# A change to a kernel

A Trainium2 kernel in raw Bass. Each change is traced through the code before it is run; then its result is given, and at the end why.

## The inputs

The reference program's inputs, by name, type and shape:

~~~text
x: float32 [6250, 256]
src: int32 [100000]
dst: int32 [100000]
edge_weight: float32 [100000]
L0_gnn_eps: float32 [1]
L0_gnn_W1: float32 [256, 256]
L0_gnn_b1: float32 [256]
L0_gnn_g1: float32 [256]
L0_gnn_be1: float32 [256]
L0_gnn_W2: float32 [256, 256]
L0_gnn_b2: float32 [256]
L0_gnn_g2: float32 [256]
L0_gnn_be2: float32 [256]
L0_ffn_Wr: float32 [256, 8]
L0_ffn_br: float32 [8]
L0_ffn_ln_g: float32 [8, 256]
L0_ffn_ln_b: float32 [8, 256]
L0_ffn_W1: float32 [8, 256, 1024]
L0_ffn_b1: float32 [8, 1024]
L0_ffn_W2: float32 [8, 1024, 256]
L0_ffn_b2: float32 [8, 256]
L1_gnn_c1_w1: float32 [256, 256]
L1_gnn_c1_b1: float32 [256]
L1_gnn_c1_w2: float32 [256, 256]
L1_gnn_c1_b2: float32 [256]
L1_gnn_c1_g: float32 [256]
L1_gnn_c1_b: float32 [256]
L1_gnn_bn1_g: float32 [256]
L1_gnn_bn1_b: float32 [256]
L1_gnn_c2_w1: float32 [256, 256]
L1_gnn_c2_b1: float32 [256]
L1_gnn_c2_w2: float32 [256, 256]
L1_gnn_c2_b2: float32 [256]
L1_gnn_c2_g: float32 [256]
L1_gnn_c2_b: float32 [256]
L1_gnn_bn2_g: float32 [256]
L1_gnn_bn2_b: float32 [256]
L1_ffn_sW1: float32 [256, 256]
L1_ffn_sb1: float32 [256]
L1_ffn_sW2: float32 [256, 128]
L1_ffn_sb2: float32 [128]
L1_ffn_sW3: float32 [128, 256]
L1_ffn_sb3: float32 [256]
L1_ffn_eW1: float32 [4, 256, 128]
L1_ffn_eb1: float32 [4, 128]
L1_ffn_eW2: float32 [4, 128, 64]
L1_ffn_eb2: float32 [4, 64]
L1_ffn_eW3: float32 [4, 64, 256]
L1_ffn_eb3: float32 [4, 256]
L1_ffn_gW: float32 [256, 4]
L1_ffn_gb: float32 [4]
~~~

## The kernel

This version passes the check below. Parts that the changes do not touch are left out, as marked.

~~~python
from contextlib import ExitStack
import numpy as np
import concourse.bass as bass
from concourse import mybir
F32 = mybir.dt.float32
I32 = mybir.dt.int32
I16 = mybir.dt.int16
BF16 = mybir.dt.bfloat16
ALU = mybir.AluOpType
ACT = mybir.ActivationFunctionType
AX = mybir.AxisListType
P = 128
N = 6250
D = 256
KD = D // P
NB = 50
FULL = N // P
REST = N - FULL * P
BLK = 2 * P
NJ = NB // 2
LAST = N - (NJ - 1) * BLK
EDGES = 100000
SRC, DST, WEIGHT = range(3)
EPT = 784
G = 4
NG = EPT // G
GE = G * P
GR = NG // 2
RING = 7
LEAD = 3
UN = 6
LR = RG = 3
COPIES = 3
MSG = LR * G * D
X_PART = 16
PROW = 6 * 2 * GE + 17 * D
SUM_ROWS = NB * P + P
ZERO = 17 * D
# ... lines 39 to 50 left out
def take(eng, sem, n=1):
    eng.wait_ge(sem, n)
    eng.sem_inc(sem, -n)
def chain(eng, ins, sem):
    ins.then_inc(sem, 1)
    take(eng, sem)
# ... lines 57 to 61 left out
        def sb(what, shape, dt=F32):
            return ctx.enter_context(nc.sbuf_tensor(f"{tag}_{what}", shape, dt))
        def sem(what):
            used.append(nc.alloc_semaphore(f"{tag}_{what}"))
            return used[-1]
# ... lines 67 to 70 left out
def flat(t):
    return t[:].rearrange("p a b -> p (a b)")
def carve(area, start, shape):
    size = int(np.prod(shape))
    v = area[:, start:start + size]
    if len(shape) == 2:
        v = v.rearrange("p (a b) -> p a b", b=shape[1])
    if len(shape) == 3:
        v = v.rearrange("p (a b c) -> p a b c", b=shape[1], c=shape[2])
    return v
# ... lines 81 to 83 left out
def prepare(nc, c, a):
    def run(block, sb, sem):
        af = flat(c.A)
# ... lines 87 to 91 left out
        at = 3 * size + ZERO
        turned = [af[0:GR, at + i * size:at + (i + 1) * size] for i in range(3)]
# ... lines 94 to 102 left out
        list_turned, list_copied = sem("list_turned"), sem("list_copied")
        range_ready, range_spread = sem("range_ready"), sem("range_spread")
        half_ready, half_out, zero_made, blank = sem("half_ready"), sem("half_out"), sem("zero_made"), sem("blank")
        def load_x(eng, lo, hi, part):
            eng.dma_start(c.X[:, lo:hi, :], a["x"][lo * P:hi * P, :].rearrange("(t p) d -> p t d", p=P)).then_inc(c.x_in[part], 16)
        @block.sync
        def _(sp):
            full = EDGES // GE
            even = (full - GR) // 16 * 16
            for i in order:
                sp.dma_start(raw[i][0:GR, 0:GE], a[names[i]][0:GR * GE].rearrange("(r e) -> r e", e=GE)).then_inc(edges_in[i], 16)
            for n, i in enumerate(order):
                e = a[names[i]]
                sp.wait_ge(pads, n + 1)
                sp.dma_start(raw[i][0:even, GE:2 * GE],
                             e[GR * GE:(GR + even) * GE].rearrange("(r e) -> r e", e=GE)).then_inc(edges_in[i], 16)
                sp.dma_start(raw[i][even:full - GR, GE:2 * GE],
                             e[(GR + even) * GE:full * GE].rearrange("(r e) -> r e", e=GE)).then_inc(edges_in[i], 16)
                sp.dma_start(raw[i][full - GR:full - GR + 1, GE:GE + EDGES % GE],
                             e[full * GE:EDGES].rearrange("(r e) -> r e", r=1)).then_inc(edges_in[i], 16)
            sp.dma_start(c.eps[:], a["L0_gnn_eps"][None, :].to_broadcast([P, 1])).then_inc(c.eps_in, 16)
# ... lines 124 to 136 left out
        @block.scalar
        def _(act):
            act.wait_ge(zero_made, 1)
# ... lines 140 to 148 stand in the diff
            pool.memset(c.upper[:], 1.0).then_inc(made, 1)
            pool.memset(c.ones[:], 1.0).then_inc(made, 1)
            pool.memset(zero[:], 0.0).then_inc(zero_made, 1)
# ... lines 152 to 154 left out
            pool.affine_select(out=c.ident[:], in_=c.ident[:], compare_op=ALU.not_equal, fill=1.0,
# ... lines 156 to 167 left out
            for lo, hi in ((0, 96), (96, REST)):
                pool.dma_start(c.X[lo:hi, FULL, :], a["x"][FULL * P + lo:FULL * P + hi, :]).then_inc(c.x_in[3], 16)
            pool.wait_ge(consts, 5)
        @block.tensor
        def _(pe):
            pe.wait_ge(consts, 1)
            for n, i in enumerate(order):
                pe.wait_ge(floats, n + 1)
                for h in range(2):
# ... lines 177 to 179 left out
                    mm.then_inc(list_turned, 1)
# ... lines 181 to 184 left out
        def _(dve):
            tt, ts = dve.tensor_tensor, dve.tensor_scalar
            dve.memset(raw[DST][:, GE:2 * GE], N - 1).then_inc(pads, 1)
            dve.memset(raw[SRC][:, GE:2 * GE], 0).then_inc(v, 1)
# ... lines 189 to 235 left out
            ts(other, row_of, -1.0, spare[:, 0:1], ALU.mult, ALU.add).then_inc(v, 1)
            dve.wait_ge(range_spread, 1)
            dve.tensor_copy(c.dst_ranges[:], c.ps[6][:, 0:NG * 2]).then_inc(v, 1)
            ts(first_node[:], first, float(P), None, ALU.mult).then_inc(v, 1)
# ... lines 240 to 242 left out
def load_w(eng, c, slot, w_dram):
    eng.dma_start(c.w[slot][:], w_dram.rearrange("(k p) n -> p k n", p=P)).then_inc(c.w_in[slot], 16)
def lanes_of(c, h):
    return flat(c.T)[:, MSG:MSG + LR * GE // 2].bitcast(I16).rearrange("p (h e) -> p h e", h=LR)[:, h % LR, :]
def load_lane(eng, c, g, h):
    eng.dma_start(lanes_of(c, h), c.src_dram[bass.ds(g * GE, GE)][None, :].to_broadcast([P, GE])).then_inc(c.lane_in[h], 16)
def scattered_sum(nc, c, a):
    LOOPS, TAIL = NG // UN, NG % UN
    NS = UN * G
    assert NS % COPIES == 0 and UN % 2 == 0 and UN % LR == 0
    def run(block, sb, sem):
        tf = flat(c.T)
        msg = carve(tf, 0, (LR * G, D))
        at = MSG + LR * GE // 2
# ... lines 257 to 263 left out
        goal, idx = sb("goal", [P, LR, G]), sb("idx", [P, LR, G], I32)
        rest = sb("rest", [P, G])
        out, mix = [c.ps[0:2], c.ps[2:4]], c.ps[4:7]
        rings = lambda name: [sem(f"{name}{h}") for h in range(LR)]
        three = lambda name: [sem(f"{name}{s}") for s in range(3)]
        v, small = sem("v"), sem("small")
# ... lines 270 to 272 left out
        fetched, out_free = pair(sem, "fetched"), pair(sem, "out_free")
        msg_ready, msg_free = rings("msg_ready"), rings("msg_free")
        added = [sem(f"added{n}") for n in range(NS)]
# ... lines 276 to 281 stand in the diff
            for t in tiles:
                act.activation(c.X[:, t, :], c.X[:, t, :], ACT.Identity, bias=minus_mean[:, t:t + 1]).then_inc(centred, 1)
        def tiles_of(eng, g):
            _, (lo, hi) = nc.values_load_multi_w_load_instructions(
                c.dst_ranges[0:1, bass.ds(g * 2, 2)], engines=[eng], min_val=0, max_val=FULL + 1,
                skip_runtime_bounds_check_because=CLAMPED)
# ... lines 288 to 297 stand in the diff
            for g in range((LOOPS - 1) * UN, NG):
                if g + 1 < NG:
                    ahead_of((g + 1) // UN, (g + 1) % UN)
                now(g // UN, g % UN)
        @block.sync
        def _(sp):
            def lane(i, h):
                take(sp, lane_free[h % LR])
# ... lines 306 to 310 left out
            with sp.Fori(1, LOOPS) as i:
                for h in range(UN):
                    lane(i, h)
            for h in range(TAIL):
                lane(LOOPS, h)
            sp.wait_ge(cols, 1)
            for lo, w, at in ((0, KD, 0), (KD * E8, KD, KD), (2 * KD * E8, KH, 2 * KD)):
                sp.dma_start(c.expert_dram[:, :, at:at + w].rearrange("e p w -> p e w"),
                             c.pcol[:, P + lo:P + lo + E8 * w].rearrange("p (e w) -> p e w", w=w)).then_inc(record_out, 16)
# ... lines 320 to 341 stand in the diff
            for h in range(TAIL):
                add_rows(LOOPS, h)
            for n in range(NS):
                pool.wait_ge(added[n], 16 * (LOOPS + (n < TAIL * G)))
        @block.scalar
        def _(act):
# ... lines 348 to 354 left out
            def ahead_of(i, h):
                lo, _ = tiles_of(mybir.EngineType.Activation, i * UN + h)
                scale_mix(lo, h % 2)
            def now(i, h):
                s, r = h % 2, h % LR
                lo, hi = tiles_of(mybir.EngineType.Activation, i * UN + h)
                with act.If(lo + 1 < hi):
                    with act.Fori(lo + 1, hi) as b:
                        scale_mix(within(b), 2)
                take(act, msg_free[r], G)
                take(act, goal_ready[r])
                act.copy(idx[:, r, :], goal[:, r, :])
                take(act, fetched[s])
                for q in range(2):
                    ins = act.activation(msg[:, r * G + q * 2:r * G + q * 2 + 2, :].rearrange("p j d -> p (j d)"), out[s][q][:], ACT.Copy)
                chain(act, ins, small)
# ... lines 371 to 376 stand in the diff
            centre(act, late_act)
            root(act, go, done, c.rstd)
            for s in range(3):
                act.sem_inc(coef_free[s], 1)
            for r in range(LR - 1):
                act.sem_inc(msg_free[r], G)
# ... lines 383 to 389 stand in the diff
                take(pe, pick_ready[s])
                take(pe, mix_free[s])
                for j in range(G):
                    mm = pe.matmul(mix[s][:, j * P:(j + 1) * P], picks[s][:, j, :], same[h % LR][:, j, :], start=True, stop=True)
# ... lines 394 to 400 left out
            def ahead_of(i, h):
                mix_picks(h, h % 2)
            def now(i, h):
                s = h % 2
                lo, hi = tiles_of(mybir.EngineType.PE, i * UN + h)
                take(pe, out_free[s])
                rows_of(lo, s, s, True)
                with pe.If(lo + 1 < hi):
                    with pe.Fori(lo + 1, hi) as b:
                        mix_picks(h, 2)
                        rows_of(within(b), s, 2, False)
                pe.matmul(out[s][1][0:32, 2 * D - 1:2 * D], c.blank[:], c.blank[:, 0:1], start=False, stop=True,
                          skip_group_check=True).then_inc(fetched[s], 1)
# ... lines 414 to 420 stand in the diff
            def lane_firsts(i, h):
                g, r = i * UN + h, h % LR
# ... lines 423 to 425 left out
                for j in range(G):
                    ins = dve.scalar_tensor_tensor(same[r][:, j, :], lane[:, j * P:(j + 1) * P], c.edges[:, SRC, bass.ds(g * G + j, 1)],
# ... lines 428 to 432 left out
                tt(goal[:, r, :], moved[:], c.row_of[:, bass.ds(g * G, G)], ALU.add).then_inc(goal_ready[r], 1)
            def pick(g, s, key):
                take(dve, pick_free[s])
                for j in range(G):
                    ins = ts(picks[s][:, j, :], c.iota[:], key(j), c.edges[:, WEIGHT, bass.ds(g * G + j, 1)], ALU.is_equal, ALU.mult)
                ins.then_inc(pick_ready[s], 1)
            def ahead_of(i, h):
                lane_firsts(i, h)
                g = i * UN + h
                pick(g, h % 2, lambda j: c.edges[:, DST, bass.ds(g * G + j, 1)])
            def now(i, h):
                g = i * UN + h
                lo, hi = tiles_of(mybir.EngineType.DVE, g)
                with dve.If(lo + 1 < hi):
                    with dve.Fori(lo + 1, hi) as b:
                        skip = nc.s_assert_within(b - lo, 1, FULL, skip_runtime_bounds_check_because=CLAMPED)
                        chain(dve, ts(rest[:], c.edges[:, DST, bass.ds(g * G, G)], c.first[:, bass.ds(skip, 1)], None, ALU.subtract), v)
                        pick(g, 2, lambda j: rest[:, j:j + 1])
# ... lines 451 to 466 left out
            def statistics():
                for part, n in ((0, X_PART // 4), (1, X_PART // 4), (2, (FULL - 2 * X_PART) // 4), (3, 2)):
                    dve.wait_ge(c.x_in[part], 16 * n)
                    if part == 1:
                        means(early, 0)
                means(late, 1)
                for t in late:
                    if t not in late_act:
                        ts(c.X[:, t, :], c.X[:, t, :], minus_mean[:, t:t + 1], None, ALU.add).then_inc(centred, 1)
                finish_stats(dve, go, done, c, v)
# ... lines 477 to 485 stand in the diff
def begin_stats(dve, act_go, c, v, at):
    st, mean, var, rstd = c.st[:, at], c.mean[:, at], c.var[:, at], c.rstd[:, at]
# ... lines 488 to 493 left out
    dve.tensor_scalar(rstd, var, EPS, None, ALU.add).then_inc(act_go, 1)
def finish_roots(dve, act_done, c, v, at):
    rstd = c.rstd[:, at]
# ... lines 497 to 499 left out
def finish_stats(dve, act_go, act_done, c, v, at=slice(0, NB)):
    begin_stats(dve, act_go, c, v, at)
    finish_roots(dve, act_done, c, v, at)
def norm_block(act, c, out, j):
    for q in range(2):
        t = j * 2 + q
        ins = act.activation(out[:, q, :], tile_at(c.X, t), ACT.Identity,
# ... lines 507 to 514 left out
def segment_sum(nc, c, edges, take_from, add_to, ranges, next_slot, next_w):
    def run(block, sb, sem):
        free = flat(c.A)
        msg = carve(free, 0, (RING * G, D))
        hot = carve(free, RING * G * D, (3, G, P))
        idx, edge = sb("idx", [P, RING, G], I32), sb("edge", [P, RING, 3, G])
# ... lines 521 to 543 left out
        def _(act):
# ... lines 545 to 548 left out
            def scale(q, h):
                act.wait_ge(landed[h], q * (16 * G) + 16 * G)
                for j in range(G):
                    m = msg[:, h * G + j, :]
                    ins = act.activation(m, m, ACT.Identity, scale=edge[:, h, WEIGHT, j:j + 1])
# ... lines 554 to 640 left out
def pair(sem, name):
    return [sem(f"{name}{s}") for s in range(2)]
# ... lines 643 to 645 left out
    at = c.pat[name][0] + skip
    return c.pcol[:, at:at + n]
def turn_to_cols(pe, c, row, turn):
    for s in range(2):
        for k in range(KD):
            mm = pe.transpose(turn[:, k * BLK + s * P:k * BLK + (s + 1) * P], row[:, s, k * P:(k + 1) * P], c.ident[:])
    return mm
def store_cols(act, c, j, src, bias):
    for m in range(KD):
        ins = act.activation(c.T[:, m, bass.ds(j * BLK, BLK)], src[:, m * BLK:(m + 1) * BLK], ACT.Identity,
                             bias=bias[:, m:m + 1])
    return ins
def apply_affine(act, c, out, src, func):
    for m in range(KD):
        ins = act.activation(out[:, m, :], src[:, m, :], func, bias=c.affine[:, 1, m:m + 1], scale=c.affine[:, 0, m:m + 1])
# ... lines 661 to 667 left out
def stats_blocks(dve, c, stats, stored):
    def one(j, n):
        take(dve, stored)
        for m in range(KD):
            ins = dve.bn_stats(stats[:, m, bass.ds(j, 1), :].rearrange("p a s -> p (a s)"), c.T[:, m, bass.ds(j * BLK, n)])
# ... lines 673 to 686 left out
def summed_product(nc, c, w, w_ready, bias, gamma, beta):
    CH = 2
    NC = -(-NJ // CH)
    RC = 4 if COPIES == 3 else 3
# ... lines 691 to 697 stand in the diff
        row_ready, row_free = pair(sem, "row_ready"), pair(sem, "row_free")
        part_in, part_free = ([sem(f"{n}{r}") for r in range(RC)] for n in ("part_in", "part_free"))
        turned, in_t, prod, out_free = pair(sem, "turned"), sem("in_t"), pair(sem, "prod"), pair(sem, "out_free")
        def part_of(j):
            return part[j // CH % RC][:, :, j % CH * 2 * D:(j % CH + 1) * 2 * D]
        @block.sync
        def _(sp):
            def load(n):
                tiles = min(2 * CH, NB - n * 2 * CH)
                for k in range(COPIES):
                    sp.dma_start(part[n % RC][:, k, 0:tiles * D],
                                 c.sum_dram[k][0:NB * P, :].rearrange("(p t) d -> p (t d)", t=NB)[:, n * 2 * CH * D:(n * 2 * CH + tiles) * D]
                                 ).then_inc(part_in[n % RC], 16)
            load(0)
            for n in range(1, NC):
                if n >= RC:
                    take(sp, part_free[n % RC])
                load(n)
        @block.scalar
        def _(act):
            def copy(j):
# ... lines 719 to 726 stand in the diff
                take(act, prod[s])
                chain(act, store_cols(act, c, j, out[s], bias), kept)
                act.sem_inc(out_free[s], 1)
                act.sem_inc(stored, 1)
            copy(0)
            for j in range(NJ):
                if j + 1 < NJ:
                    copy(j + 1)
                store(j)
            root_affine(act, c, go, done)
# ... lines 737 to 750 stand in the diff
                take(pe, out_free[s])
                product_cols(pe, w, cols_block(c, j), out[s]).then_inc(prod[s], 1)
# ... lines 753 to 756 left out
                    turn_sum(j + 1)
                product(j)
# ... lines 759 to 780 stand in the diff
                if j + 2 < NJ:
                    add_up(j + 2)
                if j >= 1:
                    stat(j - 1, BLK)
# ... lines 785 to 787 left out
def aggregate_product(nc, c, w, w_ready, bias, gamma, beta):
    def run(block, sb, sem):
# ... lines 790 to 792 left out
        prod, out_free = pair(sem, "prod"), pair(sem, "out_free")
# ... lines 794 to 819 left out
def norm_product(nc, c, w, w_ready, bias, gamma, beta):
    def run(block, sb, sem):
# ... lines 822 to 840 left out
        def _(dve):
            stat = stats_blocks(dve, c, stats, stored)
            def store(j, s, n=BLK):
                take(dve, prod[s])
                for m in range(KD):
                    ins = dve.tensor_scalar(c.T[:, m, bass.ds(j * BLK, BLK)], out[s][:, m * BLK:(m + 1) * BLK],
# ... lines 847 to 881 left out
        turn = c.ps[0:2]
        ready, free, turned, v = pair(sem, "ready"), pair(sem, "free"), pair(sem, "turned"), sem("v")
# ... lines 884 to 930 left out
        row = [sb(f"row{s}", [P, 2, D]) for s in range(2)]
        rows = c.A
        turn, out = c.ps[0:2], c.ps[2:4]
        w_in, v, go, done, kept, stored = (sem(n) for n in ("w_in", "v", "go", "done", "kept", "stored"))
        h_out, stats_ready, row_free = sem("h_out"), sem("stats_ready"), pair(sem, "row_free")
        row_ready, turned, col_ready, col_free = (pair(sem, n) for n in ("row_ready", "turned", "col_ready", "col_free"))
        prod, out_free, added = pair(sem, "prod"), pair(sem, "out_free"), sem("added")
# ... lines 938 to 983 left out
            def copy(s):
                take(dve, turned[s])
                take(dve, col_free[s])
                dve.sem_inc(row_free[s], 1)
                dve.tensor_copy(col[s][:], turn[s][:].rearrange("p (k n) -> p k n", k=KD)).then_inc(col_ready[s], 1)
# ... lines 989 to 1017 left out
        wr, br = sb("wr", [P, KD, ne]), sb("br", [P, ne])
        row = [sb(f"row{s}", [P, 2, D]) for s in range(2)]
# ... lines 1020 to 1022 left out
        logit, prob, eid, cand, pick1, pick2 = (carve(work, i * n3, (NB, ne)) for i in range(6))
        small = [carve(work, 6 * n3 + i * NB, (NB,)) for i in range(12)]
        top, total, p1, p2, first, q1, q2 = small[:7]
        tot, cum, cum2, pos = (carve(work, 3600 + i * n3, (NB, ne)) for i in range(4))
        turn, lg = c.ps[0:2], c.ps[2:4]
        w_in, v, go, done, mlp_in = (sem(n) for n in ("w_in", "v", "go", "done", "mlp_in"))
        row_ready, turned, col_ready, col_free, lg_ready = (pair(sem, n) for n in ("row_ready", "turned", "col_ready", "col_free", "lg_ready"))
# ... lines 1030 to 1035 left out
        idx = sb("idx", [P, NB, 2]) if moe else None
# ... lines 1037 to 1153 left out
            def copy(s):
                take(dve, turned[s])
                dve.sem_inc(row_free[s], 1)
                if not moe:
                    take(dve, col_free[s])
                chain(dve, dve.tensor_copy(col[s][:], turn[s][:].rearrange("p (k n) -> p k n", k=KD)), v)
                dve.sem_inc(col_ready[s], 1)
                if not moe:
                    dve.sem_inc(in_t, 1)
# ... lines 1163 to 1284 left out
        tf, af = flat(c.T), flat(c.A)
# ... lines 1286 to 1296 left out
        turn, ph, py = c.ps[0], c.ps[1:3], c.ps[3:5]
# ... lines 1298 to 1301 left out
        turned, xe_ready, h_ready, g_ready, y_read = (sem(n) for n in ("turned", "xe_ready", "h_ready", "g_ready", "y_read"))
# ... lines 1303 to 1428 left out
def combine_message(nc, c, w, w_ready, b_dram):
    PARTS = ((0, 6), (6, 16), (16, 26), (26, 38), (38, 50))
    WIDE = 12
    def run(block, sb, sem):
# ... lines 1433 to 1437 left out
        row = [sb(f"row{s}", [P, 2, D]) for s in range(2)]
        turn, out = c.ps[0:2], c.ps[2:4]
        b_in, v, go, done, stored, h_out = (sem(n) for n in ("b_in", "v", "go", "done", "stored", "h_out"))
        y_in, y_free, stats_ready = pair(sem, "y_in"), pair(sem, "y_free"), [sem(f"stats_ready{n}") for n in range(len(PARTS))]
        row_ready, turned, col_ready, row_free, col_free = (pair(sem, n) for n in ("row_ready", "turned", "col_ready", "row_free", "col_free"))
# ... lines 1443 to 1542 left out
        def _(dve):
# ... lines 1544 to 1547 left out
            for n, (lo, hi) in enumerate(PARTS):
                r = n % 2
                take(dve, y_in[r], 32)
                for k in range(2):
                    for t in range(lo, hi):
                        ins = dve.scalar_tensor_tensor(c.X[:, t, :], y[r][:, k, (t - lo) * D:(t - lo + 1) * D], c.pick[:, t, k:k + 1],
# ... lines 1554 to 1568 left out
def mlp_weights(c, a):
    af = flat(c.A)
# ... lines 1571 to 1580 left out
TAIL_PARTS = ((0, 4), (4, 9), (9, 15), (15, 23), (23, NJ))
# ... lines 1582 to 1589 left out
def last_rows_and_mlp(nc, c, a, out_dram):
    ne, W = EN, 2 * max(hi - lo for lo, hi in TAIL_PARTS)
    def run(block, sb, sem):
        af = flat(c.A)
        loads, (sw1, sw2, sw3, ew1, ew2, ew3) = mlp_weights(c, a)
        bias3 = [carve(af, 2816 + e * D, (D,)) for e in range(EN + 1)]
        lists = [sb(f"lists{s}", [ne, BLK])[:] for s in range(2)]
        h1, e1 = carve(af, 4096, (KD, BLK)), carve(af, 4608, (EN, BLK))
        h2, e2 = carve(af, 5632, (BLK,)), carve(af, 6144, (EP, BLK))
        sum_ = [carve(af, 7424 + s * 2 * D, (2, D)) for s in range(2)]
        row = [carve(af, 8448 + s * 2 * D, (2, D)) for s in range(2)]
        col = [carve(af, 9472 + s * KD * BLK, (KD, BLK)) for s in range(2)]
        logit = carve(af, 10496, (NB, ne))
        prob, cand, pick1, pick2, eid = (carve(af, 6656 + i * W * ne, (W, ne)) for i in range(5))
        small = [carve(af, 7000 + i * W, (W,)) for i in range(7)]
# ... lines 1605 to 1613 stand in the diff
        go, done, normed = sem("go"), sem("done"), sem("normed")
        row_ready, row_free = pair(sem, "row_ready"), pair(sem, "row_free")
        back, x_ready = pair(sem, "back"), pair(sem, "x_ready")
        lg_ready, list_ready, list_turned, list_read = (sem(n) for n in ("lg_ready", "list_ready", "list_turned", "list_read"))
# ... lines 1618 to 1624 left out
        last = len(TAIL_PARTS) - 1
        @block.sync
        def _(sp):
            sp.dma_start(wr[:], a["L1_ffn_gW"].rearrange("(k p) n -> p k n", p=P)).then_inc(w_in, 16)
            sp.dma_start(br[:], a["L1_ffn_gb"][None, :].to_broadcast([P, ne])).then_inc(w_in, 16)
            for view, source in loads:
                sp.dma_start(view, source).then_inc(mlp_in, 16)
            for e in range(EN):
                sp.dma_start(bias3[e], a["L1_ffn_eb3"][e:e + 1, :].to_broadcast([P, D])).then_inc(bias_in, 16)
            sp.dma_start(bias3[EN], a["L1_ffn_sb3"][None, :].to_broadcast([P, D])).then_inc(bias_in, 16)
            for j in range(NJ - 1):
                sp.wait_ge(stored, j + 1)
                sp.dma_start(out_dram[j * BLK:(j + 1) * BLK, :].rearrange("(t p) d -> p t d", p=P),
                             c.X[:, j * 2:j * 2 + 2, :]).then_inc(written, 16)
            sp.wait_ge(stored, NJ)
            for lo, hi in ((0, 96), (96, REST)):
                sp.dma_start(out_dram[FULL * P + lo:FULL * P + hi, :], c.X[lo:hi, FULL, :]).then_inc(written, 16)
# ... lines 1642 to 1645 left out
        def _(pool):
            pool.iota(eid, pattern=[[0, W], [1, ne]], base=0, channel_multiplier=0,
                      allow_small_or_imprecise_dtypes=True).then_inc(made, 1)
            def normalise(blocks):
                for b in blocks:
# ... lines 1651 to 1655 left out
                    for q in range(2):
                        t = b * 2 + q
                        ins = pool.tensor_scalar(row[b % 2][:, q, :], c.X[:, t, :], c.rstd[:, t:t + 1], c.shift[:, t:t + 1],
                                                 ALU.mult, ALU.add)
                    ins.then_inc(row_ready[b % 2], 1)
# ... lines 1661 to 1664 left out
                return [steps(at)[1] for at in POINTS if steps(at)[0] == "turn"]
# ... lines 1666 to 1676 left out
        def _(act):
            def rows_ahead(b):
                if b is None:
                    return
                s = b % 2
                if b >= 2:
                    take(act, sum_free[s])
                norm_block(act, c, sum_[s], b).then_inc(residual_ready[s], 1)
# ... lines 1685 to 1690 stand in the diff
                    act.sem_inc(row_free[b % 2], 1)
                    act.copy(cols_block(c, b), turn_at(b)[:].rearrange("p (k n) -> p k n", k=KD)).then_inc(x_ready[b % 2], 1)
                if kind == "logits":
                    take(act, lg_ready)
                    act.copy(lists[b % 2], lg_at(b)).then_inc(list_ready, 1)
            def part_root(p):
                lo, hi = TAIL_PARTS[p]
                root(act, go, done, c.rstd[:, lo * 2:hi * 2])
# ... lines 1699 to 1705 left out
            def upper():
# ... lines 1707 to 1710 left out
                for i in range(EN):
                    ins = act.activation(e1[:, i, :], up[1 + i // 2][:, i % 2 * BLK:(i % 2 + 1) * BLK], ACT.Relu, bias=e[:, i:i + 1])
                ins.then_inc(up_done, 1)
            def lower():
# ... lines 1715 to 1718 left out
                act.activation(h2, low[0][:, 0:BLK], ACT.Relu, bias=b).then_inc(low_done, 1)
            def spread_gates(j):
                for n, (lo, hi) in enumerate(TAIL_PARTS):
                    if lo == j:
                        act.wait_ge(gated, n + 1)
                act.copy(gate_rows.rearrange("p q (e h) -> p q e h", h=EH2),
                         c.gate[:, j * 2:j * 2 + 2, 0:ne][:, :, :, None].to_broadcast([P, 2, ne, EH2])).then_inc(gate_spread, 1)
# ... lines 1726 to 1744 stand in the diff
                for j in range(lo, hi):
                    i = j - lo
                    adds, steps = tail_slot(p, i)
                    ahead_adds, _ = tail_slot(p, i + 1) if j + 1 < hi else tail_slot(p + 1, 0)
                    topping = i == hi - lo - 1 and p < last
                    w = 2 * (TAIL_PARTS[p + 1][1] - TAIL_PARTS[p + 1][0]) if p < last else 0
# ... lines 1751 to 1755 left out
                    step(*steps("A"))
# ... lines 1757 to 1764 left out
                    step(*steps("D"))
# ... lines 1766 to 1768 left out
        def _(pe):
            def rows_back(b):
                if b is None:
                    return
                s = b % 2
                take(pe, cols_ready[s])
                take(pe, six_free)
                for q in range(2):
                    for k in range(KD):
                        mm = pe.transpose(six[:, q * D + k * P:q * D + (k + 1) * P], col[s][:, k, q * P:(q + 1) * P], c.ident[:])
                mm.then_inc(turned, 1)
            def step(kind, b):
                if kind == "turn":
                    take(pe, row_ready[b % 2])
                    if b > head:
                        take(pe, list_read)
                    turn_to_cols(pe, c, row[b % 2], turn_at(b)).then_inc(back[b % 2], 1)
                if kind == "logits":
                    take(pe, x_ready[b % 2])
                    for k in range(KD):
# ... lines 1789 to 1799 stand in the diff
                for m in range(KD):
                    for k in range(KD):
                        pe.matmul(up[0][:, m * BLK:(m + 1) * BLK], sw1[:, k, m * P:(m + 1) * P], x[:, k, :],
                                  start=(k == 0), stop=(k == KD - 1))
# ... lines 1804 to 1834 left out
                if q == 1:
                    mm.then_inc(res_ready, 1)
# ... lines 1837 to 1855 stand in the diff
                    adds, steps = tail_slot(p, j - lo)
                    if j + 1 < NJ:
                        upper_shared(j + 1)
                    gates_wide()
                    rows_back(adds("A"))
                    step(*steps("A"))
# ... lines 1862 to 1871 left out
                    step(*steps("D"))
        @block.vector
        def _(dve):
            tt = dve.tensor_tensor
            top, total, p1, p2, first, q1, q2 = small
            def rows_added(b):
                if b is None:
                    return
                s, x = b % 2, c.X[:, b * 2:b * 2 + 2, :]
                take(dve, residual_ready[s])
                take(dve, turned)
                dve.sem_inc(cols_free[s], 1)
                chain(dve, tt(sum_[s][:], sum_[s][:], six[:].rearrange("p (t d) -> p t d", t=2), ALU.add), v_dve)
                dve.sem_inc(six_free, 1)
                chain(dve, dve.scalar_tensor_tensor(x, sum_[s][:], 0.0, x, ALU.max, ALU.add), v_dve)
                dve.sem_inc(sum_free[s], 1)
                for q in range(2):
                    stat_tile(dve, c, b * 2 + q)
            def step(kind, b):
                if kind == "list":
                    take(dve, list_turned)
                    chain(dve, tt(logit[:, b * 2:b * 2 + 2, :], list_at(b).rearrange("p (t e) -> p t e", e=ne),
                                  br[:][:, None, :].to_broadcast([P, 2, ne]), ALU.add), v_dve)
                    dve.sem_inc(list_read, 1)
            def sums(p):
                lo, hi = TAIL_PARTS[p]
                dve.drain().then_inc(v_dve, 1)
                take(dve, v_dve)
                begin_stats(dve, go, c, v_dve, slice(lo * 2, hi * 2))
            def roots(p):
                lo, hi = TAIL_PARTS[p]
                finish_roots(dve, done, c, v_dve, slice(lo * 2, hi * 2))
                dve.sem_inc(normed, 1)
            def maxima(p):
                lo, hi = TAIL_PARTS[p]
                w = 2 * (hi - lo)
                here = logit[:, lo * 2:hi * 2, :]
                chain(dve, dve.tensor_reduce(top[:, 0:w], here, AX.X, ALU.max), v_dve)
                tt(prob[:, 0:w, :], here, bcast(top[:, 0:w], ne), ALU.subtract).then_inc(exp_go, 1)
            def choices(p):
# ... lines 1912 to 1926 left out
                tt(q1[:, 0:w], p1[:, 0:w], p1[:, 0:w], ALU.subtract).then_inc(v_dve, 1)
                tt(q2[:, 0:w], p2[:, 0:w], p1[:, 0:w], ALU.subtract).then_inc(v_dve, 1)
# ... lines 1929 to 1942 left out
            def gate_hidden():
# ... lines 1944 to 1946 left out
                tt(e, e, wide[:], ALU.mult).then_inc(e2_ready, 1)
            def result(j):
# ... lines 1949 to 1951 left out
                for e in range(ne):
                    for q in range(2):
                        dve.scalar_tensor_tensor(x[:, q, :], bias3[e], c.gate[:, j * 2 + q, e:e + 1], x[:, q, :],
                                                 ALU.mult, ALU.add).then_inc(v_dve, 1)
                    take(dve, v_dve, 2)
                take(dve, res_ready)
                chain(dve, tt(x, x, six[:].rearrange("p (t d) -> p t d", t=2), ALU.add), v_dve)
# ... lines 1959 to 1962 left out
            dve.wait_ge(made, 1)
            for b in range(*TAIL_PARTS[0]):
# ... lines 1965 to 1980 stand in the diff
                    adds, steps = tail_slot(p, i)
                    gate_hidden()
                    if i == hi - lo - 1 and p < last:
                        if p + 2 <= last:
                            roots(p + 2)
# ... lines 1986 to 1993 left out
                    step(*steps("D"))
# ... lines 1995 to 1999 left out
def build(nc, a, out_dram):
    c = Chip()
    c.pat = {}
    at = 0
    for name, rows in (("L0_gnn_b1", 2), ("L0_gnn_g1", 2), ("L0_gnn_be1", 2), ("L0_gnn_b2", 2), ("L0_gnn_g2", 2),
                       ("L0_gnn_be2", 2), ("L1_gnn_c1_b2", 2), ("L1_gnn_c1_g", 2), ("L1_gnn_c1_b", 2),
                       ("L1_gnn_bn1_g", 2), ("L1_gnn_bn1_b", 2), ("L1_gnn_c2_b2", 2), ("L1_gnn_c2_g", 2),
                       ("L1_gnn_c2_b", 2), ("L1_gnn_bn2_g", 2), ("L1_gnn_bn2_b", 2), ("L1_ffn_sb1", 2),
                       ("L1_ffn_sb2", 1), ("L1_ffn_eb1", 4), ("L1_ffn_eb2", 2)):
# ... lines 2009 to 2011 left out
    for name, at, rows in (("L0_ffn_ln_g", P, KD * E8), ("L0_ffn_ln_b", P + KD * E8, KD * E8),
                           ("L0_ffn_b1", P + 2 * KD * E8, KH * E8)):
# ... lines 2014 to 2017 left out
    c.sum_dram = [nc.dram_tensor(f"node_sums{k}", (SUM_ROWS, D), F32).ap() for k in range(COPIES)]
    c.src_dram = nc.dram_tensor("src_lanes", (NG * GE,), I16).ap()
    c.expert_dram = nc.dram_tensor("expert_cols", (E8, P, 2 * KD + KH), F32).ap()
    with ExitStack() as ctx:
        def sb(name, shape, dt=F32):
            return ctx.enter_context(nc.sbuf_tensor(name, shape, dt))
        c.X, c.A = sb("X", [P, NB, D]), sb("A", [P, NB, D])
# ... lines 2025 to 2027 left out
        c.ident, c.upper, c.ones = (sb(n, [P, P]) for n in ("ident", "upper", "ones"))
        c.node, c.mean, c.var, c.rstd, c.shift = (sb(n, [P, NB]) for n in ("node", "mean", "var", "rstd", "shift"))
        c.st = sb("st", [P, NB, 6])
        c.pcol, c.affine, c.eps = sb("pcol", [P, 2 * P]), sb("affine", [P, 2, KD]), sb("eps", [P, 1])
# ... lines 2032 to 2034 left out
        c.zeros = flat(c.A)[:, 6 * GE:6 * GE + ZERO]
# ... lines 2036 to 2039 left out
        c.blanked = [nc.alloc_semaphore(f"blanked{k}") for k in range(COPIES)]
# ... lines 2041 to 2045 left out
        c.ps = [ctx.enter_context(nc.psum_tensor(f"bank{i}", [P, 512], F32)) for i in range(8)]
# ... lines 2047 to 2076 left out
~~~

## The check

Each version is built for the chip and then run in the instruction-level simulator with its race detector on. The run must end, and the outputs must be finite and agree with the reference within bounds. A version can fail by a data race, a semaphore race, a deadlock, NaN or inf, wrong values, a read of memory that it has not written, or a refusal by the build. The simulator fills memory that was never written with NaN and refuses most reads of bytes that still belong to an earlier tile. The race detector takes semaphore waits and drains, with what follows from them, as order. Queue order serves between TensorE's matmuls and transposes, except in the row-tile case below; on another engine it does not order a compute instruction's write after an earlier compute instruction's read, whatever the distance. It also counts as data races, when nothing orders them, two engines on one PSUM bank and 32-partition quadrant, reads included; two matmuls from different row tiles of one tiling mode into one bank and quadrant; and two Pool instructions in which different Q7 cores both read or both write the same 16 partitions, the cores being counted from each operand's start partition. A wait on an engine's compute instruction covers its earlier compute instructions. Most reads of SBUF or PSUM bytes last written under another tensor's name are refused, padding included.

## Change 1, to the kernel above

~~~diff
--- before.py
+++ after.py
@@ -140,9 +140,10 @@
             act.copy(c.zeros, zero[:, 0:1].to_broadcast([P, ZERO])).then_inc(blank, 1)
             act.wait_ge(blank, 1)
             act.wait_ge(c.x_in[1], 16 * (X_PART // 4))
-            for k in range(COPIES):
+            for k in range(1, COPIES):
                 act.dma_start(c.sum_dram[k].rearrange("(p n r) d -> p n (r d)", p=P, r=ZERO // D),
                               c.zeros[:, None, :].to_broadcast([P, SUM_ROWS * D // P // ZERO, ZERO])).then_inc(c.blanked[k], 16)
+            act.dma_start(c.sum_dram[0][NB * P:SUM_ROWS, :], c.zeros[:, 0:D]).then_inc(c.blanked[0], 16)
         @block.gpsimd
         def _(pool):
             pool.memset(c.ident[:], 0.0).then_inc(made, 1)
@@ -276,6 +277,10 @@
         par_turned, cols, record_out = sem("par_turned"), sem("cols"), sem("record_out")
         scaled = sem("scaled")
         go, done, mean_ready, centred = sem("go"), sem("done"), pair(sem, "mean_ready"), sem("centred")
+        grown, begun, grown_ready = sb("grown", [P, NB]), pair(sem, "begun"), sem("grown_ready")
+        PART = 8
+        parts = [(lo, min(lo + PART, NB)) for lo in range(0, NB, PART)]
+        first_rows = [flat(c.A)[:, at:at + PART * D] for at in (6 * GE + ZERO, PROW + 2 * P)]
         early, late = range(0, FULL // 2), range(FULL // 2, NB)
         late_act = late[-10:]
         def centre(act, tiles):
@@ -288,10 +293,13 @@
             return nc.s_assert_within(lo, 0, FULL, skip_runtime_bounds_check_because=CLAMPED), hi
         def within(b):
             return nc.s_assert_within(b, 0, FULL, skip_runtime_bounds_check_because=CLAMPED)
-        def in_order(eng, ahead_of, now, between=lambda: None):
+        def in_order(eng, ahead_of, now, after=lambda n: None):
             ahead_of(0, 0)
-            between()
-            with eng.Fori(0, LOOPS - 1) as i:
+            for h in range(UN):
+                ahead_of((h + 1) // UN, (h + 1) % UN)
+                now(0, h)
+                after(h + 1)
+            with eng.Fori(1, LOOPS - 1) as i:
                 for h in range(UN):
                     ahead_of(i + (h + 1) // UN, (h + 1) % UN)
                     now(i, h)
@@ -320,22 +328,37 @@
             sp.wait_ge(record_out, 48)
         @block.gpsimd
         def _(pool):
+            def first_adds(h):
+                take(pool, msg_ready[h % LR])
+                for j in range(G):
+                    at, n = h * G + j, h * G + j - COPIES
+                    copy = 1 + at % (COPIES - 1)
+                    if at >= COPIES - 1:
+                        pool.wait_ge(added[at - COPIES + 1], 16)
+                    else:
+                        pool.wait_ge(c.blanked[copy], 16)
+                    pool.sem_inc(msg_free[n // G % LR], 1)
+                    pool.indirect_dma_start(c.sum_dram[copy],
+                                            bass.IndirectOffsetOnAxis(ap=idx[:, h % LR, j:j + 1], axis=0),
+                                            msg[:, h % LR * G + j, :], None, compute_op=ALU.add).then_inc(added[at], 16)
             def add_rows(i, h):
                 take(pool, msg_ready[h % LR])
                 for j in range(G):
                     at, n = h * G + j, h * G + j - COPIES
                     if n >= 0:
                         pool.wait_ge(added[n], i * 16 + 16)
-                    elif not isinstance(i, int) or i > 0:
+                    else:
                         pool.wait_ge(added[n + NS], i * 16)
-                    else:
-                        pool.wait_ge(c.blanked[at % COPIES], 16)
                     pool.sem_inc(msg_free[n // G % LR], 1)
                     pool.indirect_dma_start(c.sum_dram[at % COPIES],
                                             bass.IndirectOffsetOnAxis(ap=idx[:, h % LR, j:j + 1], axis=0),
                                             msg[:, h % LR * G + j, :], None, compute_op=ALU.add).then_inc(added[at], 16)
+            assert COPIES == 3 and NS % (COPIES - 1) == 0
             for h in range(UN):
-                add_rows(0, h)
+                first_adds(h)
+            pool.wait_ge(c.blanked[0], 16)
+            for n in range(2):
+                pool.wait_ge(begun[n], 16 * len(parts[n::2]))
             with pool.Fori(1, LOOPS) as i:
                 for h in range(UN):
                     add_rows(i, h)
@@ -371,6 +394,16 @@
                 act.sem_inc(out_free[s], 1)
                 act.sem_inc(same_free[r], 1)
                 act.sem_inc(msg_ready[r], 1)
+            def first_sum(n):
+                lo, hi = parts[n]
+                rows = first_rows[n % 2]
+                if n >= 2:
+                    act.wait_ge(begun[n % 2], 16 * (n // 2))
+                for t in range(lo, hi):
+                    ins = act.activation(rows[:, (t - lo) * D:(t - lo + 1) * D], c.X[:, t, :], ACT.Copy, scale=grown[:, t:t + 1])
+                chain(act, ins, small)
+                act.dma_start(c.sum_dram[0][0:NB * P, :].rearrange("(p t) d -> p (t d)", t=NB)[:, lo * D:hi * D],
+                              rows[:, 0:(hi - lo) * D]).then_inc(begun[n % 2], 16)
             act.wait_ge(mean_ready[0], 1)
             centre(act, early)
             act.wait_ge(mean_ready[1], 1)
@@ -383,7 +416,11 @@
             if COPIES < G:
                 act.sem_inc(msg_free[LR - 1], G - COPIES)
             take(act, scaled)
-            in_order(act, ahead_of, now)
+            act.wait_ge(centred, NB)
+            act.wait_ge(c.blanked[COPIES - 1], 16)
+            act.wait_ge(grown_ready, 1)
+            first_sum(0)
+            in_order(act, ahead_of, now, lambda n: first_sum(n) if n < len(parts) else None)
         @block.tensor
         def _(pe):
             def mix_picks(h, s):
@@ -414,7 +451,8 @@
             pe.wait_ge(c.par_in, 16 * len(c.pat))
             for w in range(2):
                 pe.transpose(c.ps[7][:, w * P:w * P + P], c.prow[:, w, :], c.ident[:]).then_inc(par_turned, 1)
-            in_order(pe, ahead_of, now, lambda: pe.wait_ge(centred, NB))
+            pe.wait_ge(centred, NB)
+            in_order(pe, ahead_of, now)
         @block.vector
         def _(dve):
             tt, ts = dve.tensor_tensor, dve.tensor_scalar
@@ -477,9 +515,11 @@
                 dve.sem_inc(scaled, 1)
                 dve.wait_ge(c.eps_in, 16)
                 chain(dve, ts(c.eps[:], c.eps[:], 1.0, None, ALU.add), v)
+                ts(grown[:], c.rstd[:], c.eps[:, 0:1], None, ALU.mult).then_inc(grown_ready, 1)
                 dve.wait_ge(par_turned, 2)
                 dve.tensor_copy(c.pcol[:], c.ps[7][:, 0:2 * P]).then_inc(cols, 1)
-            in_order(dve, ahead_of, now, statistics)
+            statistics()
+            in_order(dve, ahead_of, now)
     stage(nc, run, "scattered_sum")
 def stat_tile(dve, c, t):
     return dve.bn_stats(c.st[:, bass.ds(t, 1), :].rearrange("p a s -> p (a s)"), tile_at(c.X, t))
@@ -691,7 +731,6 @@
     def run(block, sb, sem):
         row = [sb(f"row{s}", [P, 2, D]) for s in range(2)]
         stats, agg = sb("stats", [P, KD, NJ, 6]), sb("agg", [P, KD, 2])
-        grown = sb("grown", [P, NB])
         part = [carve(flat(c.A), r * COPIES * CH * BLK * KD, (COPIES, CH * BLK * KD)) for r in range(RC)]
         turn, out = c.ps[0:2], c.ps[2:4]
         v, go, done, kept, stored = (sem(n) for n in ("v", "go", "done", "kept", "stored"))
@@ -719,8 +758,6 @@
                 s = j % 2
                 take(act, turned[s])
                 act.sem_inc(row_free[s], 1)
-                if j % CH == CH - 1:
-                    act.sem_inc(part_free[j // CH % RC], 1)
                 act.copy(cols_block(c, j), turn[s][:].rearrange("p (k n) -> p k n", k=KD)).then_inc(in_t, 1)
             def store(j):
                 s = j % 2
@@ -737,14 +774,9 @@
         @block.tensor
         def _(pe):
             def turn_sum(j):
-                s, last = j % 2, part_of(j)[:, COPIES - 1, :]
+                s = j % 2
                 take(pe, row_ready[s])
-                for q in range(2):
-                    for k in range(KD):
-                        at = turn[s][:, k * BLK + q * P:k * BLK + (q + 1) * P]
-                        pe.matmul(at, row[s][:, q, k * P:(k + 1) * P], c.ident[:], start=True, stop=False)
-                        mm = pe.matmul(at, last[:, q * D + k * P:q * D + (k + 1) * P], c.ident[:], start=False, stop=True)
-                mm.then_inc(turned[s], 1)
+                turn_to_cols(pe, c, row[s], turn[s]).then_inc(turned[s], 1)
             def product(j):
                 s = j % 2
                 take(pe, in_t)
@@ -759,22 +791,20 @@
         @block.vector
         def _(dve):
             def add_up(j):
-                s, p = j % 2, part_of(j)
+                s, p, r = j % 2, part_of(j), j // CH % RC
                 if j % CH == 0:
-                    take(dve, part_in[j // CH % RC], 16 * COPIES)
+                    take(dve, part_in[r], 16 * COPIES)
                 for k in range(1, COPIES - 1):
                     chain(dve, dve.tensor_tensor(p[:, 0, :], p[:, 0, :], p[:, k, :], ALU.add), v)
                 take(dve, row_free[s])
-                for q in range(2):
-                    dve.scalar_tensor_tensor(row[s][:, q, :], c.X[:, j * 2 + q, :], grown[:, j * 2 + q:j * 2 + q + 1],
-                                             p[:, 0, q * D:(q + 1) * D], ALU.mult, ALU.add).then_inc(v, 1)
-                take(dve, v, 2)
+                chain(dve, dve.tensor_tensor(row[s][:].rearrange("p q d -> p (q d)"), p[:, 0, :], p[:, COPIES - 1, :], ALU.add), v)
+                if j % CH == CH - 1:
+                    dve.sem_inc(part_free[r], 1)
                 dve.sem_inc(row_ready[s], 1)
             stat = stats_blocks(dve, c, stats, stored)
             for s in range(2):
                 dve.sem_inc(row_free[s], 1)
                 dve.sem_inc(out_free[s], 1)
-            chain(dve, dve.tensor_scalar(grown[:], c.rstd[:], c.eps[:, 0:1], None, ALU.mult), v)
             add_up(0)
             add_up(1)
             for j in range(NJ):
@@ -1605,9 +1635,10 @@
         wr, br = sb("wr", [P, KD, ne]), sb("br", [P, ne])
         up, low, wide, six, seven = c.ps[0:3], c.ps[3:5], c.ps[5], c.ps[6], c.ps[7]
         head = TAIL_PARTS[0][1]
-        turn_at = lambda b: up[2] if b < head and b % 2 else seven
-        lg_at = lambda b: (up[0] if b < head else seven)[0:ne, 0:BLK]
-        list_at = lambda b: (up[1] if b < head else seven)[:, BLK:BLK + 2 * ne]
+        turn_at = lambda b: (seven, up[2], low[0], low[1])[b] if b < head else seven
+        lg_at = lambda b: (up[0], wide)[b // 2][0:ne, b % 2 * BLK:(b % 2 + 1) * BLK] if b < head else seven[0:ne, 0:BLK]
+        list_at = lambda b: up[1][:, b * 2 * ne:(b + 1) * 2 * ne] if b < head else seven[:, BLK:BLK + 2 * ne]
+        head_lists = carve(af, 10800, (head // 2, 2 * BLK))[0:ne]
         w_in, mlp_in, v, v_dve, made = (sem(n) for n in ("w_in", "mlp_in", "v", "v_dve", "made"))
         residual_ready, sum_free, cols_ready, cols_free = (pair(sem, n) for n in ("residual_ready", "sum_free", "cols_ready", "cols_free"))
         turned, six_free, res_ready = sem("turned"), sem("six_free"), sem("res_ready")
@@ -1685,6 +1716,7 @@
                 if b >= 2:
                     take(act, cols_free[s])
                 apply_affine(act, c, col[s], cols_block(c, b), ACT.Identity).then_inc(cols_ready[s], 1)
+            assert TAIL_PARTS[0] == (0, 4) and TAIL_PARTS[1] == (4, 9)
             def step(kind, b):
                 if kind == "turn":
                     take(act, back[b % 2])
@@ -1726,19 +1758,20 @@
             w0 = 2 * (TAIL_PARTS[0][1] - TAIL_PARTS[0][0])
             for b in range(*TAIL_PARTS[0]):
                 rows_ahead(b)
+            rows_ahead(head)
+            rows_ahead(head + 1)
             part_root(0)
             step("turn", 0)
-            for b in range(1, head + 1):
-                rows_ahead(TAIL_PARTS[1][0] + b - 1)
-                if b < head:
-                    step("turn", b)
-                step("logits", b - 1)
+            for b in range(1, head):
+                step("turn", b)
+                rows_ahead(head + 1 + b)
+            for n, bank in enumerate((up[0], wide)):
+                take(act, lg_ready, 2)
+                act.copy(head_lists[:, n, :], bank[0:ne, :]).then_inc(list_ready, 1)
+            part_root(1)
             first_exp(w0)
             upper()
             second_exp(w0)
-            for b in range(TAIL_PARTS[1][0] + head, TAIL_PARTS[1][1]):
-                rows_ahead(b)
-            part_root(1)
             spread_gates(0)
             rows_ahead(tail_slot(0, 0)[0]("A"))
             for p, (lo, hi) in enumerate(TAIL_PARTS):
@@ -1789,11 +1822,11 @@
                         mm = pe.matmul(lg_at(b), wr[:, k, :], cols_block(c, b)[:, k, :], start=(k == 0), stop=(k == KD - 1))
                     mm.then_inc(lg_ready, 1)
                 if kind == "list":
-                    take(pe, list_ready)
-                    if 0 < b < head:
-                        take(pe, list_read)
+                    if b >= head or b % 2 == 0:
+                        take(pe, list_ready)
+                    here = lists[b % 2] if b >= head else head_lists[:, b // 2, b % 2 * BLK:(b % 2 + 1) * BLK]
                     for q in range(2):
-                        mm = pe.transpose(list_at(b)[:, q * ne:(q + 1) * ne], lists[b % 2][:, q * P:(q + 1) * P], c.ident[0:ne, 0:ne])
+                        mm = pe.transpose(list_at(b)[:, q * ne:(q + 1) * ne], here[:, q * P:(q + 1) * P], c.ident[0:ne, 0:ne])
                     mm.then_inc(list_turned, 1)
             def upper_shared(j):
                 x = cols_block(c, j)
@@ -1837,19 +1870,25 @@
             pe.wait_ge(w_in, 32)
             for b in range(*TAIL_PARTS[0]):
                 rows_back(b)
+            rows_back(head)
             step("turn", 0)
-            for b in range(1, head + 1):
-                rows_back(TAIL_PARTS[1][0] + b - 1)
-                if b < head:
-                    step("turn", b)
-                step("logits", b - 1)
-                step("list", b - 1)
+            step("turn", 1)
+            rows_back(head + 1)
+            step("turn", 2)
+            rows_back(head + 2)
+            step("turn", 3)
+            step("logits", 0)
+            step("logits", 1)
+            rows_back(head + 3)
+            step("logits", 2)
+            step("logits", 3)
+            rows_back(head + 4)
+            for b in range(head):
+                step("list", b)
             pe.wait_ge(mlp_in, 16 * len(loads))
+            upper_shared(0)
             take(pe, list_read)
-            upper_shared(0)
             upper_experts(0)
-            for b in range(TAIL_PARTS[1][0] + head, TAIL_PARTS[1][1]):
-                rows_back(b)
             lower()
             for p, (lo, hi) in enumerate(TAIL_PARTS):
                 for j in range(lo, hi):
@@ -1965,16 +2004,17 @@
                 rows_added(b)
             sums(0)
             roots(0)
-            for b in range(1, head + 1):
-                rows_added(TAIL_PARTS[1][0] + b - 1)
-                step("list", b - 1)
+            for b in range(*TAIL_PARTS[1]):
+                rows_added(b)
+            sums(1)
+            take(dve, list_turned, head)
+            chain(dve, tt(logit[:, 0:2 * head, :], up[1][:, 0:2 * head * ne].rearrange("p (t e) -> p t e", e=ne),
+                          br[:][:, None, :].to_broadcast([P, 2 * head, ne]), ALU.add), v_dve)
+            dve.sem_inc(list_read, 1)
             maxima(0)
+            roots(1)
             choices(0)
             gates(0)
-            for b in range(TAIL_PARTS[1][0] + head, TAIL_PARTS[1][1]):
-                rows_added(b)
-            sums(1)
-            roots(1)
             for p, (lo, hi) in enumerate(TAIL_PARTS):
                 for j in range(lo, hi):
                     i = j - lo
~~~

### Trace

1. Hunks in order.
   - prepare, Activation: copies 1 and 2 of `sum_dram` are still blanked whole; copy 0 gets only rows `NB*P:SUM_ROWS`.
   - scattered_sum setup: `grown`, `begun`, `grown_ready`, seven `parts`, two `first_rows` areas in A.
   - `in_order`: trip 0 is peeled with an `after` hook; the loop starts at 1.
   - Pool: `first_adds` uses copies 1 and 2; then waits on `blanked[0]` and `begun`.
   - Activation: `first_sum` scales X and stores it in copy 0.
   - PE and DVE: `centred` and `statistics` now come before `ahead_of(0,0)`.
   - summed_product: X term gone, `part_free` moves to DVE, PE transposes `row`.
   - Tail: PSUM banks, `head_lists`, and the order on four engines for the first two parts.

2. Is copy 0 fully written? `parts` is (0,8),(8,16)...(48,50), tiles 0 to 49. The target view `(p t) d -> p (t d)` with t=50 covers rows 0..6399, and the blank covers 6400..6527. The reader uses the same `(p t)` view. Each part puts X tile t in slot t, as the old term `c.X[:, j*2+q, :]` times `grown` did. Closed.

3. Do the `first_rows` areas fit? GE=512, ZERO=4352, so area 0 is 7424..9472. PROW=6144+4352=10496, so area 1 is 10752..12800. A holds 50*256=12800, an exact fit. `c.zeros` is 3072..7424 and is disjoint from both, so blanking DMAs still reading it are safe. The parameter rows occupy 256 elements at PROW, just below area 1. The prepare stage used 7424 upward for `turned`; the stage end is left out.

4. Hazards in `first_sum`. Before n=0, Activation waits `centred` >= 50, `grown_ready` and `blanked[2]`. X was written by DVE and Activation, both counted by `centred`. `chain(act, ins, small)` covers all eight activations before the DMA. Reuse: n=2 waits `begun[0]`>=16, n=4 waits 32, n=6 waits 48; n=3 and n=5 wait `begun[1]` at 16 and 32. Each value is all that was issued on that semaphore, so it means landed data, as "DMA: Bandwidth & Descriptors" in the Trainium skill requires. Pool waits 64 and 48, matching 4 and 3 parts.

5. Accumulates on one copy must be ordered, since that same page warns that overlapping accumulates lose writes. In `first_adds`, at=0 uses copy 1 and at=1 copy 2, each behind its blanking; at=2 waits `added[0]` on copy 1. The last two are at=22 (copy 1) and at=23 (copy 2). Then `add_rows(1,0)`: at=0 goes to copy 0 after `begun` and `blanked[0]`; at=1 goes to copy 1 after `added[22]`>=16; at=2 to copy 2 after `added[23]`. at=3 waits `added[0]`>=32, again copy 0. From there the distance is 3 throughout, and NS=24 is divisible by 3. Closed.

6. Are message slots freed too soon? At `at`, message n=at-3 is released. Pool's previous step already waited `added[at-3]`. For at=0..2 n is negative, giving three increments on `msg_free[2]`, plus G-COPIES=1 from Activation: 4 tokens. Across the boundary, at=0 of trip 1 waits `added[21]` and releases its message. Closed.

7. Could the peel deadlock? NG=196, LOOPS=32, TAIL=4. Trip 0 ends with `ahead_of(1,0)`; the loop from 1 begins with `now(1,0)`, and the tail starts at 186. Activation reaches `first_sum(6)` after `now(0,5)`, which needs messages 8..11 freed at at=11..14, inside `first_adds`. Pool waits for `begun` only after `first_adds(5)`, fed by `now(0,5)`. No cycle. PE transposes into `ps[7]` before waiting `centred`, so DVE's `par_turned` wait is met. Activation takes `scaled` before `grown_ready`, in DVE's own order.

8. summed_product. DVE chains the sum over all three copies, then increments `part_free[r]` for odd j. PE no longer reads `part`, so DVE is the last reader. There are 12 increments and takes for n=4..12, so 9 are consumed. `turn_to_cols` writes `k*BLK+s*P` from `row[:, s, k*P...]`, the same layout as the removed matmuls. Local `grown` is gone together with its readers.

9. Tail PSUM. Turns 0..3 use ps7, ps2, ps3, ps4; logits use ps0 for b=0,1 and ps5 for b=2,3; lists use ps1 columns 0..31; rows_back uses ps6. Does logits(1) with `start=True` hurt logits(0)? "PSUM — Partial Sum Buffer" says bits are cleared, not data, and group 0 is finished. Activation reads ps0 after two `lg_ready` counts while PE may write ps5, another bank.

10. Reuse of those banks. `upper_shared(0)` rewrites ps0 after list(0) took `list_ready` for the ps0 copy. Experts rewrite ps1 and ps2 after `take(pe, list_read)`; ps2's reader is covered by `x_ready[1]`. ps3 and ps4 are covered by the later `x_ready` takes, ps5 by the second `list_ready`, ps7 by `x_ready[0]`. `list_read` is given once and taken once for the head; `turn` takes only for b > head.

11. Trip through the head. Activation: rows 0..5, root(0), turn 0, turn 1, rows 6, turn 2, rows 7, turn 3, rows 8. PE: rows_back 4, turns 0 and 1, back 5, turn 2, back 6, turn 3, logits 0 and 1, back 7, logits 2 and 3, back 8, lists. rows_ahead(5) needs only rows_added(3), so root(0) is reached and DVE's `roots(0)` ends. back 7 needs rows_ahead(7), after turn 2, already issued by PE. back 8 needs rows 8, after turn 3. `x_ready[0]` may hold 2, both from Activation in order, and each take matches the earlier block. No cycle.

12. Part 1 statistics. DVE issues `sums(1)`, takes `list_turned` at 4, adds, then `maxima(0)` and `roots(1)`. Activation does both list copies, then `part_root(1)`, then `first_exp`. The list copies need only PE logits, so `done` arrives. The logits add reads 32 columns as [8,4], slot b*2+q, as written.

13. `head_lists` is 10800..11824 on partitions 0..3, above `logit` (10496..10696) and within A. Other carves of lines 1618 to 1624 are left out. Activation writes both halves before PE reads them, via `list_ready`; list(1) and list(3) use the half already waited for.

14. Forecast: a pass. The riskiest new access is the accumulate into copy 0 after the plain stores of scaled X. It is closed by `pool.wait_ge(begun[n], 16 * len(parts[n::2]))` together with `pool.wait_ge(c.blanked[0], 16)`. What remains is an unseen carve near 10800 in A, or a builder limit reached by the peeled trip.

Verdict before the run: it passes the check (chance of passing: 84 in 100).

### Result

The version passed the check.

## Why change 1 passed

A near version failed with a semaphore race:

~~~text
SemaphoreRace: Activation (I-992) waits for semaphore $189 scattered_sum284_begun >= 16, which can be met by Activation (I-830) (incremented it to 16) and also by Activation (I-925) (incremented it to 32): on hardware the wait may pass after either.
~~~

From that version to this one:

~~~diff
--- before.py
+++ after.py
@@ -278,5 +278,5 @@
         scaled = sem("scaled")
         go, done, mean_ready, centred = sem("go"), sem("done"), pair(sem, "mean_ready"), sem("centred")
-        grown, begun, grown_ready = sb("grown", [P, NB]), sem("begun"), sem("grown_ready")
+        grown, begun, grown_ready = sb("grown", [P, NB]), pair(sem, "begun"), sem("grown_ready")
         PART = 8
         parts = [(lo, min(lo + PART, NB)) for lo in range(0, NB, PART)]
@@ -358,5 +358,6 @@
                 first_adds(h)
             pool.wait_ge(c.blanked[0], 16)
-            pool.wait_ge(begun, 16 * len(parts))
+            for n in range(2):
+                pool.wait_ge(begun[n], 16 * len(parts[n::2]))
             with pool.Fori(1, LOOPS) as i:
                 for h in range(UN):
@@ -398,10 +399,10 @@
                 rows = first_rows[n % 2]
                 if n >= 2:
-                    act.wait_ge(begun, 16 * (n - 1))
+                    act.wait_ge(begun[n % 2], 16 * (n // 2))
                 for t in range(lo, hi):
                     ins = act.activation(rows[:, (t - lo) * D:(t - lo + 1) * D], c.X[:, t, :], ACT.Copy, scale=grown[:, t:t + 1])
                 chain(act, ins, small)
                 act.dma_start(c.sum_dram[0][0:NB * P, :].rearrange("(p t) d -> p (t d)", t=NB)[:, lo * D:hi * D],
-                              rows[:, 0:(hi - lo) * D]).then_inc(begun, 16)
+                              rows[:, 0:(hi - lo) * D]).then_inc(begun[n % 2], 16)
             act.wait_ge(mean_ready[0], 1)
             centre(act, early)
~~~

The easiest place to break is the reuse of the two `first_rows` areas. Part 2 rewrites the area that part 0's DMA reads, while part 1's DMA may still be in flight.

The near version put both DMAs on one `begun` and waited `16 * (n - 1)`. At n=2 that is 16, while 32 had been issued. The message fits this: a wait for >= 16 can be met by I-830 (to 16) or by I-925 (to 32). Only the DMAs of `first_sum` increment `begun`, so the counts 16 and 32 are those of parts 0 and 1. The Trainium skill's DMA page gives the chip's side: DMAs finish out of order, and two in flight on one semaphore can fill each other's count. Part 0's rows could then be overwritten before they are read.

Now `act.wait_ge(begun[n % 2], 16 * (n // 2))` waits for everything issued on its own semaphore: 16, 32, 48 on `begun[0]` for n=2, 4, 6, and 16, 32 on `begun[1]` for n=3, 5. The deciding rule, from the message and that page, is that a partial count across in-flight DMAs whose increments nothing orders identifies none of them.

Pool's waits for 64 and 48 cover all seven parts before the first accumulate into copy 0. The near version's 112 was also a full count, so its fault lay in the reuse wait.

The trace in hindsight. The forecast was right. Step 4 decided it: it ran every reuse wait and noted that each value equals all that was issued on that semaphore. Step 5 closed the order of the accumulates.

Step 7 is false in two phrases. "Trip 0 ends with `ahead_of(1,0)`": its last calls are `ahead_of(1,0)`, `now(0,5)` and `after(6)`. "the loop from 1 begins with `now(1,0)`": its first call is `ahead_of(1,1)`. The deadlock argument does not depend on either. Step 1 is also false in saying that the tail changes the order on four engines: its hunks touch Activation, PE and DVE, which is three, and leave Pool as it was.

Steps 3 and 13 rested partly on left-out lines about other areas in A. The pass settles, for the simulator, the doubts in step 14 about a carve near 10800 and a builder limit.

To carry over. When a change double-buffers the source of DMA stores, check that each reuse wait equals everything issued so far on its semaphore, or that every increment beyond its count is ordered after the wait or after the increments it counts; if neither holds, give each buffer its own.
